# A change to a kernel

A Trainium2 kernel in raw Bass. Each change is traced through the code before it is run; then its result is given, and at the end why.

## The inputs

The reference program's inputs, by name, type and shape:

~~~text
L0_attn_x: float32 [4, 512, 128]
L0_attn_Wq: float32 [128, 128]
L0_attn_Wk: float32 [128, 128]
L0_attn_Wv: float32 [128, 128]
L0_attn_Wg: float32 [128, 128]
L0_attn_Wgk1: float32 [128, 16]
L0_attn_Wgk2: float32 [16, 128]
L0_attn_bgk2: float32 [128]
L0_attn_gamma: float32 [128]
L0_attn_beta: float32 [128]
L0_attn_Wout: float32 [128, 128]
L0_ffn_w1_w: float32 [512, 128]
L0_ffn_w1_s: float32 [512]
L0_ffn_w2_w: float32 [512, 128]
L0_ffn_w2_s: float32 [512]
L0_ffn_h1_w: float32 [512, 512]
L0_ffn_h1_s: float32 [512]
L0_ffn_h2_w: float32 [512, 512]
L0_ffn_h2_s: float32 [512]
L0_ffn_w3_w: float32 [128, 512]
L0_ffn_w3_s: float32 [128]
~~~

## The kernel

This version passes the check below. Parts that the changes do not touch are left out, as marked.

~~~python
from contextlib import ExitStack
import concourse.bass as bass
from concourse import mybir
P = 128
F32 = mybir.dt.float32
F32R = mybir.dt.float32r
ALU = mybir.AluOpType
ACT = mybir.ActivationFunctionType
EPS = 1e-5
GATE_SCALE = 1.0 / 16.0
SILU_SET, GELU_SET = "silu_and_others", "gelu_and_others"
def gla_ffn_kernel(nc, x, xT0, proj, gk1T, gk2, bias, cols, Wout, w12T, hT, w3T, out):
    B, L, HID = x.shape
    RANK = gk1T.shape[0]
    D_HID = w12T.shape[2]
    HEADS = 16
    DH = HID // HEADS
    TILES = L // P
    OB = D_HID // P
    assert HID == P and L == 512 and DH == 8 and OB == 4
    with ExitStack() as ctx:
        def sb(name, shape, dt=F32):
            return ctx.enter_context(nc.sbuf_tensor(name, shape, dt))
        def sem(name):
            return ctx.enter_context(nc.semaphore(name))
        def arena(name, nbytes, *tensors):
            base = -(-nc.sbuf_base // 32) * 32
            slab = sb(name, [P, nbytes // 4])
            return [nc.alloc_sbuf_tensor_at(n, shape, dt, offset=base + off) for n, shape, dt, off in tensors]
        ROW = L * 4
        x_hi, x_lo, f1_hi, f1_lo = arena(
            "place_f1", 2 * B * ROW, ("x_hi", [P, B, L], F32R, 0), ("x_lo", [P, B, L], F32R, B * ROW),
            ("f1_hi", [P, OB, L], F32R, 0), ("f1_lo", [P, OB, L], F32R, OB * ROW))
        h_raw, f2_hi, f2_lo = arena(
            "place_f2", 2 * OB * ROW, ("h_raw", [P, 2, OB, D_HID], F32, 0),
            ("f2_hi", [P, OB, L], F32R, 0), ("f2_lo", [P, OB, L], F32R, OB * ROW))
        w12_raw, w3_raw, out_tok = arena(
            "place_out", B * ROW, ("w12_raw", [P, 2, D_HID], F32, 0), ("w3_raw", [P, OB, HID], F32, 2 * ROW),
            ("out_tok", [P, B, TILES, HID], F32, 0))
        rep_f, xT0_raw, y = arena(
            "place_y", 4 * ROW, ("rep_f", [P, DH, P], F32, 0), ("xT0_raw", [P, L], F32, 3 * ROW), ("y", [P, 4, L], F32, 0))
        x_tok = sb("x_tok", [P, B, TILES, HID])
        proj_raw = sb("proj_raw", [P, 4, HID])
        proj_hi = sb("proj_hi", [P, 5, HID], F32R)
        proj_lo = sb("proj_lo", [P, 5, HID], F32R)
        wgk1T = sb("wgk1T", [RANK, HID])
        bias_row = sb("bias_row", [1, HID])
        bias_hi = sb("bias_hi", [1, HID], F32R)
        bias_lo = sb("bias_lo", [1, HID], F32R)
        wgk2 = sb("wgk2", [RANK, HID])
        wout = sb("wout", [P, HID])
        wout_beta = sb("wout_beta", [P, HID])
        VECS = 4 * OB + 3
# ... lines 54 to 58 left out
        h_hi = sb("h_hi", [P, 2, OB, D_HID], F32R)
        h_lo = sb("h_lo", [P, 2, OB, D_HID], F32R)
        w3_hi = sb("w3_hi", [P, OB, HID], F32R)
        w3_lo = sb("w3_lo", [P, OB, HID], F32R)
        ident = sb("ident", [P, P])
        center = sb("center", [P, P])
        rep = sb("rep", [P, DH, P], F32R)
        lo_sums = sb("lo_sums", [P, 6])
        lo_any = sb("lo_any", [P, 6])
        lo_flag = sb("lo_flag", [1, 1], mybir.dt.int32)
        ones = sb("ones", [P, 1])
        half_neg = sb("half_neg", [P, TILES])
        eps = sb("eps", [P, TILES])
        kv_tok = sb("kv_tok", [P, B, TILES, 2 * HID])
        q_hi = sb("q_hi", [P, B, L], F32R)
        q_lo = sb("q_lo", [P, B, L], F32R)
        silu_g = sb("silu_g", [P, B, L])
        z_a, x2_hi, x2_lo = arena(
            "place_x2", 2 * ROW, ("z_a", [P, 2, L], F32, 0), ("x2_hi", [P, L], F32R, 0), ("x2_lo", [P, L], F32R, ROW))
        gate = sb("gate", [P, B, L])
        u_tok = sb("u_tok", [P, TILES, DH, P])
        state = sb("state", [P, 3, L])
# ... lines 81 to 91 left out
        SLOTS = 3
# ... lines 93 to 100 left out
        A = [ctx.enter_context(nc.psum_tensor(f"att{i}", [P, L], F32)) for i in range(4)]
        F = [ctx.enter_context(nc.psum_tensor(f"ffn{i}", [P, L], F32)) for i in range(4)]
# ... lines 103 to 105 left out
        qg_w_loaded = sem("qg_w_loaded")
# ... lines 107 to 111 left out
        w12_loaded = sem("w12_loaded")
        h1_loaded = sem("h1_loaded")
        h2_loaded = sem("h2_loaded")
        w3_loaded = sem("w3_loaded")
        consts_zero = sem("consts_zero")
        consts_ready = sem("consts_ready")
        rep_ready = sem("rep_ready")
        ones_row_ready = sem("ones_row_ready")
        proj_hi_ready = sem("proj_hi_ready")
        proj_lo_ready = sem("proj_lo_ready")
        gk12_ready = sem("gk12_ready")
        w12_hi_loaded = sem("w12_hi_loaded")
        h1_hi_loaded = sem("h1_hi_loaded")
# ... lines 125 to 138 left out
        kv_copied = sem("kv_copied")
        z_ready = sem("z_ready")
        q_ready = sem("q_ready")
        g_ready = sem("g_ready")
        q_hi_ready = sem("q_hi_ready")
        q_lo_ready = sem("q_lo_ready")
# ... lines 145 to 148 left out
        z_log_ready = sem("z_log_ready")
# ... lines 150 to 152 left out
        q_rep_ready = sem("q_rep_ready")
        scanned = sem("scanned")
        y_ready = sem("y_ready")
# ... lines 156 to 200 left out
        out_rows = out.rearrange("b (j p) c -> b p j c", p=P)
        def tile(j):
            return slice(j * P, (j + 1) * P)
        def flat(t):
            return t.rearrange("p a d -> p (a d)")
# ... lines 206 to 211 left out
        WG = len(weight_groups)
        ALL_BLOCKS = [(layer, o) for layer in range(3) for o in range(OB)]
        ON_POOL = [(0, 0), (0, 1), (0, 2), (1, 0), (1, 1)]
        ON_DVE = [n for n in ALL_BLOCKS if n not in ON_POOL]
        hidden = ((f1_hi, f1_lo), (f2_hi, f2_lo), (f1_hi, f1_lo))
        def rested(b, layer, o):
            side, order = (pool_rested, ON_POOL) if (layer, o) in ON_POOL else (dve_rested, ON_DVE)
            return side, len(order) * b + order.index((layer, o)) + 1
        def out_bank(layer, o):
            return F[((2 * o + 1) % 4, o, (o + 2) % 4)[layer]]
        def full_block(layer, o):
            if (layer, o) not in ON_POOL:
                return out_bank(layer, o)[:]
            return full[:, o % SLOTS]
        W3_BANK, Y_BANK = F[2], A[0]
        def q_bank(b, k):
            first_row = isinstance(b, int) and b == 0
            return A[k % 2 if first_row else 1 - k % 2]
        HALVES = (slice(0, L // 2), slice(L // 2, L))
        LAST_W3 = (F[2], F[3])
        LAST_Y = (A[0], A[1])
        X_BANK = (None, F[0], F[1], F[2])
        Z_BANK = (A[3], F[3], F[0], F[1])
        KV_BANKS = ((A[1], A[2]), (F[3], F[2]), (F[3], F[2]), (F[3], F[2]))
        Q_BANK = (A[0], F[0], F[0], F[0])
        G_BANK = (F[1], F[2], F[3], F[0])
        U_ON_DVE, LATER_U_ON_DVE = (2, 3), 1
        block = ctx.enter_context(nc.Block())
        @block.sync
        def _(sp):
            sp.dma_start(xT0_raw[:], xT0).then_inc(xT0_loaded, 16)
            sp.dma_start(proj_raw[:, 0:2], proj[:, 0:2]).then_inc(kv_w_loaded, 16)
            sp.dma_start(wgk1T[:], gk1T).then_inc(gk_loaded, 16)
            sp.dma_start(wgk2[:], gk2).then_inc(gk_loaded, 16)
            sp.dma_start(bias_row[:], bias).then_inc(gk_loaded, 16)
            sp.dma_start(proj_raw[:, 2:4], proj[:, 2:4]).then_inc(qg_w_loaded, 16)
            sp.dma_start(x_tok[:, 1], x_rows[1]).then_inc(x_loaded[1], 16)
            sp.dma_start(w12_raw[:], w12T).then_inc(w12_loaded, 16)
            for b in range(2, B):
                sp.dma_start(x_tok[:, b], x_rows[b]).then_inc(x_loaded[b], 16)
            sp.dma_start(h_raw[:, 0], hT[:, 0]).then_inc(h1_loaded, 16)
            sp.dma_start(vec_cols[:], cols).then_inc(vecs_loaded, 16)
            sp.dma_start(wout[:], Wout).then_inc(wout_loaded, 16)
            sp.dma_start(h_raw[:, 1], hT[:, 1]).then_inc(h2_loaded, 16)
            sp.dma_start(w3_raw[:], w3T).then_inc(w3_loaded, 16)
            sp.dma_start(x_tok[:, 0], x_rows[0]).then_inc(x_loaded[0], 16)
            def store_out(b):
                sp.wait_ge(out_ready, TILES * (b + 1) + 1)
                sp.dma_start(out_rows[b], out_tok[:, b]).then_inc(out_stored, 16)
            with sp.Fori(0, B - 1) as b:
                store_out(b)
            for h in range(2):
                pair = slice(2 * h, 2 * h + 2)
                sp.wait_ge(out_ready, TILES * (B - 1) + 2 * (h + 1) + 1)
                sp.dma_start(out_rows[B - 1][:, pair], out_tok[:, B - 1, pair]).then_inc(out_stored, 16)
            sp.wait_ge(out_stored, 16 * (B + 1))
        @block.gpsimd
        def _(pool):
            nc.gpsimd.memset(ident[:], 0.0).then_inc(consts_zero, 1)
            nc.gpsimd.memset(rep_f[:], 0.0).then_inc(consts_zero, 1)
            nc.gpsimd.memset(center[:], -1.0 / P).then_inc(consts_zero, 1)
            pool.wait_ge(consts_zero, 1)
            nc.gpsimd.affine_select(out=ident[:], in_=ident[:], compare_op=ALU.not_equal, fill=1.0, base=0,
                                    pattern=[[-1, P]], channel_multiplier=1).then_inc(consts_ready, 1)
            nc.gpsimd.memset(ones_row[:].bitcast(F32), 1.0).then_inc(ones_row_ready, 1)
            pool.wait_ge(consts_zero, 2)
            rep_v = rep_f[:].rearrange("p k (h v) -> p k h v", v=DH)
            nc.gpsimd.affine_select(out=rep_v, in_=rep_v, compare_op=ALU.not_equal, fill=1.0, base=0,
                                    pattern=[[-1, DH], [-DH, HEADS], [0, DH]],
                                    channel_multiplier=1).then_inc(consts_ready, 1)
            nc.gpsimd.memset(half_neg[:], -0.5).then_inc(consts_ready, 1)
            nc.gpsimd.memset(eps[:], EPS).then_inc(consts_ready, 1)
            nc.gpsimd.memset(ones[:], 1.0).then_inc(consts_ready, 1)
            pool.wait_ge(consts_zero, 3)
            nc.gpsimd.affine_select(out=center[:], in_=center[:], compare_op=ALU.not_equal, fill=1.0 - 1.0 / P, base=0,
                                    pattern=[[-1, P]], channel_multiplier=1).then_inc(consts_ready, 1)
            pool.wait_ge(consts_ready, 6)
            def outer_products(b, tiles):
                for j in tiles:
                    if j == 0:
                        if not (isinstance(b, int) and b == 0):
                            pool.wait_ge(uT_ready, DH * b)
                    pool.wait_ge(kv_copied, 2 * b + j // 2 + 1)
                    k_b = kv_tok[:, b, j, 0:HID].rearrange("p (h k) -> p k h", k=DH)
                    v_b = kv_tok[:, b, j, HID:2 * HID].rearrange("p (h v) -> p h v", v=DH)
                    nc.gpsimd.tensor_tensor(
                        u_tok[:, j].rearrange("p k (h v) -> p k h v", v=DH),
                        v_b.unsqueeze(1).to_broadcast([P, DH, HEADS, DH]),
                        k_b.unsqueeze(3).to_broadcast([P, DH, HEADS, DH]), ALU.mult).then_inc(u_ready, 1)
            def sum_over_k(b, ks):
                for k in ks:
                    pool.wait_ge(y_ready, DH * b + k + 1)
                    if k == 1:
                        if not (isinstance(b, int) and b == 0):
                            pool.wait_ge(oT_ready, b)
                        first = y[:, 0]
                    else:
                        pool.wait_ge(summed, (DH - 3) * b + k - 1)
                        first = o_acc[:]
                    nc.gpsimd.tensor_tensor(o_acc[:], first, y[:, k % 4], ALU.add).then_inc(summed, 1)
            def rstd_of(b, var, var_ready, rstd, rstd_ready):
                pool.wait_ge(var_ready, b + 1)
                nc.gpsimd.tensor_tensor(rstd[:], var[:], half_neg[:], ALU.pow).then_inc(rstd_ready, 1)
            def o_rstd_of(b):
                rstd_of(b, o_var, o_var_ready, o_rstd, o_rstd_ready)
            def r_rstd_of(b):
                rstd_of(b, r_var, r_var_ready, r_rstd, r_rstd_ready)
            def e_rstd_of(b):
                rstd_of(b, e_var, e_var_ready, e_rstd, e_rstd_ready)
                pool.wait_ge(e_rstd_ready, b + 1)
                pool.wait_ge(e_minus_ready, b + 1)
                pool.wait_ge(out_ready, TILES * b + 1)
                nc.gpsimd.tensor_tensor(e_shift[:], e_minus[:], e_rstd[:], ALU.mult).then_inc(e_shift_ready, 1)
            def rest(b, layer, o):
                if layer == 0:
                    pool.wait_ge(f1_hi_ready, OB * b + o + 1)
                    pool.wait_ge(f1_ready, OB * b + o + 1)
                else:
                    pool.wait_ge(gelu_ready, 2 * OB * b + OB * (layer - 1) + o + 1)
                hi, lo = hidden[layer]
                nc.gpsimd.tensor_tensor(lo[:, o], full_block(layer, o), hi[:, o].bitcast(F32),
                                        ALU.subtract).then_inc(pool_rested, 1)
            def weight_lo(n):
                raw, hi, lo, (raw_loaded, hi_loaded) = weight_groups[n]
                pool.wait_ge(raw_loaded, 16)
                pool.wait_ge(hi_loaded, 16)
                nc.gpsimd.tensor_tensor(lo, raw, hi.bitcast(F32), ALU.subtract).then_inc(wT_lo_ready, 1)
# ... lines 339 to 385 left out
            for h in range(2):
                pair = slice(2 * h, 2 * h + 2)
                pool.wait_ge(e_var_ready, B + h)
                nc.gpsimd.tensor_tensor(e_rstd[:, pair], e_var[:, pair], half_neg[:, pair],
                                        ALU.pow).then_inc(e_rstd_ready, 1)
                pool.wait_ge(e_rstd_ready, B + h)
                pool.wait_ge(e_minus_ready, B + h)
                pool.wait_ge(out_ready, TILES * (B - 1) + 1)
                nc.gpsimd.tensor_tensor(e_shift[:, pair], e_minus[:, pair], e_rstd[:, pair],
                                        ALU.mult).then_inc(e_shift_ready, 1)
        @block.tensor
        def _(pe):
            def three_passes(ps, wh, wl, mh, ml, start=True, stop=True, before_lo=None):
                nc.tensor.matmul(ps, wh, mh, start=start, stop=False)
                nc.tensor.matmul(ps, wl, mh, start=False, stop=False)
                if before_lo is not None:
                    pe.wait_ge(*before_lo)
                return nc.tensor.matmul(ps, wh, ml, start=False, stop=stop)
            def transpose_x(b):
                pe.wait_ge(x_loaded[b], 16)
                for j in range(TILES):
                    last = nc.tensor.transpose(X_BANK[b][:, tile(j)], x_tok[:, b, j, :], ident[:])
                last.then_inc(xT_ready, 1)
            def project_kv(b):
                if b == 0:
                    pe.wait_ge(x_hi_ready, 1)
                    pe.wait_ge(x_lo_ready, 1)
                    pe.wait_ge(proj_lo_ready, 1)
                kv_h = proj_hi[:, 0:2, :].rearrange("p n c -> p (n c)")
                kv_l = proj_lo[:, 0:2, :].rearrange("p n c -> p (n c)")
                for pair in range(2):
                    if b == 1:
                        pe.wait_ge(*((z_log_ready, 2), (x_lo_ready, 4))[pair])
                    elif b >= 2:
                        pe.wait_ge(kv_copied, 2 * (b - 1) + pair + 1)
                    for half in range(2):
                        t = tile(2 * pair + half)
                        ps = KV_BANKS[b][pair][:, half * 2 * HID:(half + 1) * 2 * HID]
                        nc.tensor.matmul(ps, x_hi[:, b, t], kv_h, start=True, stop=False)
                        nc.tensor.matmul(ps, x_hi[:, b, t], kv_l, start=False, stop=False)
                        last = nc.tensor.matmul(ps, x_lo[:, b, t], kv_h, start=False, stop=True)
                    last.then_inc(kv_ready, 1)
            def project(b, n, bank, ready):
                three_passes(bank[:], proj_hi[:, n], proj_lo[:, n], x_hi[:, b], x_lo[:, b]).then_inc(ready, 1)
            def project_z(b):
                pe.wait_ge(proj_lo_ready, 2)
                pe.wait_ge(x_lo_ready, b + 1)
                pe.wait_ge(bias_hi_ready, 1)
                pe.wait_ge(ones_row_ready, 1)
                pe.wait_ge(bias_lo_ready, 1)
                bank = Z_BANK[b][:]
                nc.tensor.matmul(bank, bias_hi[:], ones_row[:], start=True, stop=False)
                nc.tensor.matmul(bank, bias_lo[:], ones_row[:], start=False, stop=False)
                three_passes(bank, proj_hi[:, 4], proj_lo[:, 4], x_hi[:, b], x_lo[:, b],
                             start=False).then_inc(z_ready, 1)
            def project_q(b):
                pe.wait_ge(proj_lo_ready, 3)
                if b == 1:
                    pe.wait_ge(z_log_ready, 3)
                elif b >= 2:
                    pe.wait_ge(q_lo_ready, b)
                project(b, 2, Q_BANK[b], q_ready)
            def project_g(b):
                pe.wait_ge(*((z_log_ready, 4), (kv_copied, 2 * B), (kv_copied, 2 * B - 1), (q_lo_ready, B))[b])
                project(b, 3, G_BANK[b], g_ready)
            def replicate_q(b, k):
                if k == 0:
                    if isinstance(b, int) and b == 0:
                        pe.wait_ge(q_lo_ready, 1)
                    else:
                        pe.wait_ge(x2_lo_ready, b)
                elif k == 1:
                    if isinstance(b, int) and b == 0:
                        pe.wait_ge(kv_copied, 1)
                    else:
                        pe.wait_ge(x2_ready, TILES * b)
                        pe.wait_ge(e_sum_ready, b)
                else:
                    pe.wait_ge(y_ready, DH * b + k - 1)
                nc.tensor.matmul(q_bank(b, k)[:], rep[:, k], q_hi[:, b], start=True, stop=False)
                nc.tensor.matmul(q_bank(b, k)[:], rep[:, k], q_lo[:, b], start=False, stop=True).then_inc(q_rep_ready, 1)
            def transpose_u(b, k):
                if k == 0:
                    pe.wait_ge(u_ready, TILES * (b + 1))
                    if not (isinstance(b, int) and b == 0):
                        pe.wait_ge(o_stats_ready, TILES * b)
                elif k == 1:
                    if isinstance(b, int) and b == 0:
                        pe.wait_ge(z_log_ready, 1)
                    else:
                        pe.wait_ge(gated, b)
                else:
                    pe.wait_ge(scanned, DH * b + k - 1)
                for j in range(TILES):
                    last = nc.tensor.transpose(A[2 + k % 2][:, tile(j)], u_tok[:, j, k], ident[:])
                last.then_inc(uT_ready, 1)
            def transpose_o(b):
                pe.wait_ge(o_ready, b + 1)
                for j in range(TILES):
                    last = nc.tensor.transpose(A[2][:, tile(j)], o_acc[:, tile(j)], ident[:])
                last.then_inc(oT_ready, 1)
            def center_o(b):
                pe.wait_ge(o_ready, b + 1)
                nc.tensor.matmul(A[3][:], center[:], o_acc[:], start=True, stop=True).then_inc(centered, 1)
            def project_beta(b):
                pe.wait_ge(silu_g_ready, b + 1)
                pe.wait_ge(wout_beta_ready, 1)
                for j in range(TILES):
                    last = nc.tensor.matmul(G_BANK[b][:, tile(j)], silu_g[:, b, tile(j)], wout_beta[:],
                                            start=True, stop=True)
                last.then_inc(beta_part_ready, 1)
            def project_out(b):
                pe.wait_ge(gated, b + 1)
                for j in range(TILES):
                    last = nc.tensor.matmul(A[0][:, tile(j)], og[:, tile(j)], wout[:], start=True, stop=True)
                last.then_inc(r_ready, 1)
            def transpose_x2(b):
                for j in range(TILES):
                    pe.wait_ge(x2_ready, TILES * b + j + 1)
                    last = nc.tensor.transpose(A[1][:, tile(j)], x2[:, j], ident[:])
                last.then_inc(x2T_ready, 1)
# ... lines 507 to 565 left out
            def ffn_out_rest(b):
                for c in range(OB):
                    pe.wait_ge(*rested(b, 2, c))
                    last = nc.tensor.matmul(W3_BANK[:], w3_hi[:, c], f1_lo[:, c], start=False, stop=(c == OB - 1))
                last.then_inc(w3_ready, 1)
# ... lines 571 to 589 left out
            def transpose_y(b):
                pe.wait_ge(yT_ready, b + 2)
                for j in range(TILES):
                    last = nc.tensor.transpose(Y_BANK[:, tile(j)], yT[:, tile(j)], ident[:])
                last.then_inc(y_tok_ready, 1)
            def count_lo():
                pe.wait_ge(lo_any_ready, 1)
                pe.wait_ge(y_ready, DH)
                for n in range(WG):
                    last = nc.tensor.matmul(A[1][0:1, 0:1], lo_any[:, n:n + 1], ones[:], start=(n == 0),
                                            stop=(n == WG - 1))
                last.then_inc(lo_count_ready, 1)
            def first_layer(b, f, with_lo, follows):
                if follows:
# ... lines 604 to 660 left out
                        ffn_hidden_rest(B - 1, layer, o)
                last_out(with_lo)
            pe.wait_ge(gk_loaded, 48)
            nc.tensor.matmul(A[3][:, P:2 * P], wgk1T[:], wgk2[:], start=True, stop=True).then_inc(gk12_ready, 1)
            project_kv(0)
            project_z(0)
            project_q(0)
            pe.wait_ge(consts_ready, 1)
            transpose_x(1)
            transpose_u(0, 0)
            transpose_u(0, 1)
            pe.wait_ge(rep_ready, 1)
            replicate_q(0, 0)
            replicate_q(0, 1)
            transpose_x(2)
            project_z(1)
            transpose_u(0, 2)
            replicate_q(0, 2)
            transpose_x(3)
            for k in range(3, DH):
                transpose_u(0, k)
                replicate_q(0, k)
                if k == 3:
                    project_z(2)
                elif k == 4:
                    project_z(3)
                elif k == 5:
                    project_kv(1)
                    project_q(1)
                elif k == 6:
                    project_kv(2)
            project_q(2)
            project_g(0)
            project_kv(3)
            transpose_o(0)
            center_o(0)
            project_beta(0)
            project_q(3)
            project_g(1)
            project_g(2)
            project_out(0)
            project_g(3)
            project_beta(1)
            project_beta(2)
# ... lines 705 to 713 left out
        def _(act):
            def round_x(b):
                if b == 0:
                    act.wait_ge(xT0_loaded, 16)
                    nc.scalar.copy(x_hi[:, 0], xT0_raw[:]).then_inc(x_hi_ready, 1)
                else:
                    act.wait_ge(xT_ready, b)
                    nc.scalar.copy(x_hi[:, b], X_BANK[b][:]).then_inc(x_hi_ready, 1)
            def copy_kv(b):
                for pair in range(2):
                    act.wait_ge(kv_ready, 2 * b + pair + 1)
                    nc.scalar.copy(kv_tok[:, b, 2 * pair:2 * pair + 2, :].rearrange("p j c -> p (j c)"),
                                   KV_BANKS[b][pair][:]).then_inc(kv_copied, 1)
            def round_q(b):
                act.wait_ge(q_ready, b + 1)
                nc.scalar.copy(q_hi[:, b], Q_BANK[b][:]).then_inc(q_hi_ready, 1)
            def log_part(b):
                act.wait_ge(z_ready, b + 1)
                if b >= 2:
                    act.wait_ge(z_log_ready, b - 1)
                z = z_a[:, b % 2]
                nc.scalar.activation(z, Z_BANK[b][:], ACT.Abs).then_inc(z_abs_ready, 1)
                act.wait_ge(z_abs_ready, b + 1)
                nc.scalar.activation(z, z, ACT.Exp, scale=-1.0).then_inc(z_exp_ready, 1)
                act.wait_ge(z_exp_ready, b + 1)
                nc.scalar.activation(z, z, ACT.Ln, bias=1.0).then_inc(z_ln_ready, 1)
            def gates(b):
                act.wait_ge(z_log_ready, b + 1)
                nc.scalar.activation(gate[:, b], gate[:, b], ACT.Exp, scale=GATE_SCALE).then_inc(gate_ready, 1)
            def silu_of_g(b):
                act.wait_ge(g_ready, b + 1)
                nc.scalar.activation(silu_g[:, b], G_BANK[b][:], ACT.Silu).then_inc(silu_g_ready, 1)
            def fold_beta():
                act.wait_ge(wout_loaded, 16)
                act.wait_ge(vecs_loaded, 16)
                nc.scalar.activation(wout_beta[:], wout[:], ACT.Identity, scale=beta_col).then_inc(wout_beta_ready, 1)
            def keep_x2(b):
                act.wait_ge(x2_ready, TILES * (b + 1))
                nc.scalar.copy(x_tok[:, b], x2[:]).then_inc(x2_kept, 1)
            def round_x2(b):
                act.wait_ge(x2T_ready, b + 1)
                if not (isinstance(b, int) and b == 0):
                    act.wait_ge(b_ready, OB * b)
                nc.scalar.copy(x2_hi[:], A[1][:]).then_inc(x2_hi_ready, 1)
            def ffn_silu(b, o):
                act.wait_ge(a_ready, OB * b + o + 1)
# ... lines 760 to 765 left out
            def ffn_round(b, o):
                act.wait_ge(f1_ready, OB * b + o + 1)
                nc.scalar.copy(f1_hi[:, o], full_block(0, o)).then_inc(f1_hi_ready, 1)
            def ffn_gelu(b, layer, o):
                n = 2 * OB * b + OB * (layer - 1) + o + 1
# ... lines 771 to 779 left out
            def scale_y(b):
                act.wait_ge(w3_ready, b + 1)
                nc.scalar.activation(yT[:], W3_BANK[:], ACT.Identity, scale=w3_col).then_inc(yT_ready, 1)
# ... lines 783 to 788 left out
            def sum_lo(n):
                scratch = full[:, 0:2].rearrange("p n t -> p (n t)")
                _, _, lo, _ = weight_groups[n]
                act.wait_ge(wT_lo_ready, n + 1)
                if n >= 1:
                    act.wait_ge(lo_summed, n)
                nc.scalar.activation(scratch[:, 0:lo.shape[1]], lo.bitcast(F32), ACT.Abs,
                                     accum_out=lo_sums[:, n:n + 1]).then_inc(lo_summed, 1)
# ... lines 797 to 816 left out
                first_layer(a, f, out_too)
            nc.scalar.preload_act_table_set("natural_log_exp_and_others")
            round_x(0)
            act.wait_ge(kv_w_loaded, 16)
            nc.scalar.copy(proj_hi[:, 0:2], proj_raw[:, 0:2]).then_inc(proj_hi_ready, 1)
            act.wait_ge(gk12_ready, 1)
            nc.scalar.copy(proj_hi[:, 4], A[3][:, P:2 * P]).then_inc(proj_hi_ready, 1)
            act.wait_ge(gk_loaded, 48)
            nc.scalar.copy(bias_hi[:], bias_row[:]).then_inc(bias_hi_ready, 1)
            act.wait_ge(qg_w_loaded, 16)
            nc.scalar.copy(proj_hi[:, 2:4], proj_raw[:, 2:4]).then_inc(proj_hi_ready, 1)
            act.wait_ge(consts_ready, 6)
            nc.scalar.copy(rep[:], rep_f[:]).then_inc(rep_ready, 1)
            copy_kv(0)
            log_part(0)
            round_q(0)
            round_x(1)
            gates(0)
            round_x(2)
            log_part(1)
            round_x(3)
            gates(1)
            log_part(2)
            log_part(3)
            gates(2)
            sum_lo(0)
            copy_kv(1)
            round_q(1)
            gates(3)
            copy_kv(2)
            round_q(2)
            sum_lo(1)
            copy_kv(3)
            nc.scalar.preload_act_table_set(SILU_SET)
            silu_of_g(0)
            fold_beta()
            sum_lo(2)
            sum_lo(3)
            round_q(3)
            sum_lo(4)
            silu_of_g(1)
            silu_of_g(2)
            sum_lo(5)
            silu_of_g(3)
            round_x2(0)
# ... lines 862 to 877 left out
            for h, half in enumerate(HALVES):
                act.wait_ge(w3_ready, B + h)
                nc.scalar.activation(yT[:, half], LAST_W3[h][:, half], ACT.Identity, scale=w3_col).then_inc(yT_ready, 1)
            for h in range(2):
                act.wait_ge(e_rstd_ready, B + h)
# ... lines 883 to 887 left out
        def _(dve):
            def rest_of_x(b):
                dve.wait_ge(x_hi_ready, b + 1)
                raw = xT0_raw if b == 0 else X_BANK[b]
                nc.vector.tensor_tensor(x_lo[:, b], raw[:], x_hi[:, b].bitcast(F32),
                                        ALU.subtract).then_inc(x_lo_ready, 1)
            def outer_product(b, j):
                dve.wait_ge(kv_copied, 2 * b + j // 2 + 1)
                if not (isinstance(b, int) and b == 0):
                    dve.wait_ge(uT_ready, DH * b)
                k_b = kv_tok[:, b, j, 0:HID].rearrange("p (h k) -> p k h", k=DH)
                v_b = kv_tok[:, b, j, HID:2 * HID].rearrange("p (h v) -> p h v", v=DH)
                nc.vector.tensor_tensor(
                    u_tok[:, j].rearrange("p k (h v) -> p k h v", v=DH),
                    v_b.unsqueeze(1).to_broadcast([P, DH, HEADS, DH]),
                    k_b.unsqueeze(3).to_broadcast([P, DH, HEADS, DH]), ALU.mult).then_inc(u_ready, 1)
            def log_gate(b):
                dve.wait_ge(z_ln_ready, b + 1)
                nc.vector.scalar_tensor_tensor(gate[:, b], Z_BANK[b][:], 0.0, z_a[:, b % 2], ALU.min,
                                               ALU.subtract).then_inc(z_log_ready, 1)
            def rest_of_q(b):
                dve.wait_ge(q_hi_ready, b + 1)
                nc.vector.tensor_tensor(q_lo[:, b], Q_BANK[b][:], q_hi[:, b].bitcast(F32),
                                        ALU.subtract).then_inc(q_lo_ready, 1)
            def scan(b, k):
                dve.wait_ge(uT_ready, DH * b + k + 1)
                if k == 0:
                    dve.wait_ge(gate_ready, b + 1)
                if k >= 3:
                    dve.wait_ge(y_ready, DH * b + k - 2)
                elif not (isinstance(b, int) and b == 0):
                    dve.wait_ge(y_ready, DH * b)
                nc.vector.tensor_tensor_scan(state[:, k % 3], gate[:, b], A[2 + k % 2][:], 0.0,
                                             ALU.mult, ALU.add).then_inc(scanned, 1)
            def read_out(b, k):
                dve.wait_ge(q_rep_ready, DH * b + k + 1)
                dve.wait_ge(scanned, DH * b + k + 1)
                if k >= 4:
                    dve.wait_ge(summed, (DH - 3) * b + max(k - 4, 1))
                elif not (isinstance(b, int) and b == 0):
                    dve.wait_ge(summed, (DH - 3) * b)
                    dve.wait_ge(o_ready, b)
                nc.vector.tensor_tensor(y[:, k % 4], q_bank(b, k)[:], state[:, k % 3], ALU.mult).then_inc(y_ready, 1)
            def last_sums(b):
                dve.wait_ge(y_ready, DH * (b + 1))
                nc.vector.tensor_tensor(y[:, 3], y[:, 2], y[:, 3], ALU.add).then_inc(pair_ready, 1)
                dve.wait_ge(summed, (DH - 3) * (b + 1))
                dve.wait_ge(pair_ready, b + 1)
                nc.vector.tensor_tensor(o_acc[:], o_acc[:], y[:, 3], ALU.add).then_inc(o_ready, 1)
            def token_stats(b, bank, stats, stats_ready):
                for j in range(TILES):
                    nc.vector.bn_stats(stats[:, j], bank[:, tile(j)]).then_inc(stats_ready, 1)
            def mean_and_variance(b, stats, stats_ready, mv, mv_ready, var, var_ready):
                dve.wait_ge(stats_ready, TILES * (b + 1))
# ... lines 942 to 945 left out
                nc.vector.tensor_tensor(var[:], mv[:, :, 1], eps[:], ALU.add).then_inc(var_ready, 1)
            def normalise(dst, dst_ready, bank, mv, rstd):
                for j in range(TILES):
                    nc.vector.tensor_scalar(dst[:, j], bank[:, tile(j)], mv[:, j, 0:1], rstd[:, j:j + 1],
                                            ALU.subtract, ALU.mult).then_inc(dst_ready, 1)
            def o_token_stats(b):
                dve.wait_ge(oT_ready, b + 1)
                token_stats(b, A[2], o_stats, o_stats_ready)
            def o_mean_and_variance(b):
                mean_and_variance(b, o_stats, o_stats_ready, o_mv, o_mv_ready, o_var, o_var_ready)
            def add_beta_part(b):
                dve.wait_ge(beta_part_ready, b + 1)
                dve.wait_ge(x_loaded[b], 16)
                row = x_tok[:, b].rearrange("p j c -> p (j c)")
                nc.vector.tensor_tensor(row, G_BANK[b][:], row, ALU.add).then_inc(beta_part_added, 1)
            def apply_gate(b):
                dve.wait_ge(centered, b + 1)
                if isinstance(b, int) and b == 0:
                    dve.wait_ge(silu_g_ready, 1)
                if not (isinstance(b, int) and b == 0):
                    dve.wait_ge(r_ready, b)
                nc.vector.scalar_tensor_tensor(og[:], A[3][:], gamma_col, silu_g[:, b], ALU.mult,
                                               ALU.mult).then_inc(gated, 1)
            def add_x(b):
                dve.wait_ge(r_ready, b + 1)
                dve.wait_ge(o_rstd_ready, b + 1)
                if isinstance(b, int) and b == 0:
                    dve.wait_ge(beta_part_added, 1)
                for j in range(TILES):
                    nc.vector.scalar_tensor_tensor(A[0][:, tile(j)], A[0][:, tile(j)], o_rstd[:, j:j + 1],
                                                   x_tok[:, b, j], ALU.mult, ALU.add).then_inc(x1_ready, 1)
                dve.wait_ge(x1_ready, TILES * (b + 1))
                token_stats(b, A[0], r_stats, r_stats_ready)
                mean_and_variance(b, r_stats, r_stats_ready, r_mv, r_mv_ready, r_var, r_var_ready)
# ... lines 980 to 985 left out
            def rest_of_x2(b):
                dve.wait_ge(x2_hi_ready, b + 1)
                nc.vector.tensor_tensor(x2_lo[:], A[1][:], x2_hi[:].bitcast(F32), ALU.subtract).then_inc(x2_lo_ready, 1)
# ... lines 989 to 1004 left out
            def add_x2(b):
                dve.wait_ge(y_tok_ready, b + 1)
                dve.wait_ge(x2_kept, b + 1)
                nc.vector.tensor_tensor(out_tok[:, b].rearrange("p j c -> p (j c)"), Y_BANK[:],
                                        x_tok[:, b].rearrange("p j c -> p (j c)"), ALU.add).then_inc(e_sum_ready, 1)
            def e_statistics(b):
                dve.wait_ge(e_sum_ready, b + 2)
                dve.sem_inc(stats_seen, 1)
                token_stats(b, out_tok[:, b].rearrange("p j c -> p (j c)"), e_stats, e_stats_ready)
            def e_mean_and_variance(b):
                mean_and_variance(b, e_stats, e_stats_ready, e_mv, e_mv_ready, e_var, e_var_ready)
                nc.vector.tensor_scalar(e_minus[:], e_mv[:, :, 0], -1.0, 1.0, ALU.mult,
                                        ALU.mult).then_inc(e_minus_ready, 1)
# ... lines 1018 to 1070 left out
            dve.sem_inc(yT_ready, 1)
            rest_of_x(0)
            dve.wait_ge(proj_hi_ready, 1)
            nc.vector.tensor_tensor(proj_lo[:, 0:2], proj_raw[:, 0:2], proj_hi[:, 0:2].bitcast(F32),
                                    ALU.subtract).then_inc(proj_lo_ready, 1)
            dve.wait_ge(proj_hi_ready, 2)
            nc.vector.tensor_tensor(proj_lo[:, 4], A[3][:, P:2 * P], proj_hi[:, 4].bitcast(F32),
                                    ALU.subtract).then_inc(proj_lo_ready, 1)
            dve.wait_ge(bias_hi_ready, 1)
            nc.vector.tensor_tensor(bias_lo[:], bias_row[:], bias_hi[:].bitcast(F32),
                                    ALU.subtract).then_inc(bias_lo_ready, 1)
            outer_product(0, U_ON_DVE[0])
            dve.wait_ge(proj_hi_ready, 3)
            nc.vector.tensor_tensor(proj_lo[:, 2:4], proj_raw[:, 2:4], proj_hi[:, 2:4].bitcast(F32),
                                    ALU.subtract).then_inc(proj_lo_ready, 1)
            outer_product(0, U_ON_DVE[1])
            log_gate(0)
            rest_of_q(0)
            rest_of_x(1)
            scan(0, 0)
            scan(0, 1)
            read_out(0, 0)
            rest_of_x(2)
            read_out(0, 1)
            scan(0, 2)
            rest_of_x(3)
            scan(0, 3)
            read_out(0, 2)
            log_gate(1)
            scan(0, 4)
            read_out(0, 3)
            scan(0, 5)
            read_out(0, 4)
            log_gate(2)
            scan(0, 6)
            read_out(0, 5)
            log_gate(3)
            rest_of_q(1)
            scan(0, 7)
            read_out(0, 6)
            read_out(0, 7)
            last_sums(0)
            rest_of_q(2)
            o_token_stats(0)
            o_mean_and_variance(0)
            apply_gate(0)
            rest_of_q(3)
            add_beta_part(0)
            add_x(0)
            dve.wait_ge(lo_summed, WG)
            nc.vector.tensor_scalar(lo_any[:], lo_sums[:], 0.0, 1.0, ALU.not_equal, ALU.mult).then_inc(lo_any_ready, 1)
            x2_normalise(0)
            flag_lo()
# ... lines 1124 to 1164 left out
def laid_out(inputs):
    import numpy as np
    get = {k.split("_", 1)[1]: np.asarray(v) for k, v in inputs.items()}
    D_HID, HID = get["ffn_w1_w"].shape
    OB = D_HID // HID
    x = get["attn_x"]
    proj = np.stack([get[f"attn_{n}"] for n in ("Wk", "Wv", "Wq", "Wg")], axis=1)
    cols = [get[f"ffn_{n}"].reshape(OB, HID) for n in ("w1_s", "w2_s", "h1_s", "h2_s")]
    cols += [get[n].reshape(1, HID) for n in ("ffn_w3_s", "attn_gamma", "attn_beta")]
    hT = [get[f"ffn_{n}"].T.reshape(OB, HID, D_HID) for n in ("h1_w", "h2_w")]
    laid = {
        "x": x, "xT0": x[0].T, "proj": proj, "gk1T": get["attn_Wgk1"].T, "gk2": get["attn_Wgk2"],
        "bias": get["attn_bgk2"].reshape(1, HID), "cols": np.concatenate(cols, axis=0).T,
# ... lines 1178 to 1182 left out
def kernel(**inputs):
# ... lines 1184 to 1187 left out
    args = [nc.dram_tensor(n, a.shape, mybir.dt.from_np(a.dtype), kind="ExternalInput").ap()
            for n, a in arrays.items()]
    out = nc.dram_tensor("out_0", inputs['L0_attn_x'].shape, F32, kind="ExternalOutput").ap()
# ... lines 1191 to 1194 left out
~~~

## The check

Each version is built for the chip and then run in the instruction-level simulator with its race detector on. The run must end, and the outputs must be finite and agree with the reference within bounds. A version can fail by a data race, a semaphore race, a deadlock, NaN or inf, wrong values, a read of memory that it has not written, or a refusal by the build. The simulator fills memory that was never written with NaN and refuses most reads of bytes that still belong to an earlier tile.

## Change 1, to the kernel above

~~~diff
--- before.py
+++ after.py
@@ -38,11 +38,11 @@
             "place_out", B * ROW, ("w12_raw", [P, 2, D_HID], F32, 0), ("w3_raw", [P, OB, HID], F32, 2 * ROW),
             ("out_tok", [P, B, TILES, HID], F32, 0))
         rep_f, xT0_raw, y = arena(
-            "place_y", 4 * ROW, ("rep_f", [P, DH, P], F32, 0), ("xT0_raw", [P, L], F32, 3 * ROW), ("y", [P, 4, L], F32, 0))
+            "place_y", 4 * ROW, ("rep_f", [P, DH // 2, P], F32, 0), ("xT0_raw", [P, L], F32, 3 * ROW), ("y", [P, 4, L], F32, 0))
         x_tok = sb("x_tok", [P, B, TILES, HID])
-        proj_raw = sb("proj_raw", [P, 4, HID])
-        proj_hi = sb("proj_hi", [P, 5, HID], F32R)
-        proj_lo = sb("proj_lo", [P, 5, HID], F32R)
+        proj_raw = sb("proj_raw", [P, 5, HID])
+        proj_hi = sb("proj_hi", [P, 6, HID], F32R)
+        proj_lo = sb("proj_lo", [P, 6, HID], F32R)
         wgk1T = sb("wgk1T", [RANK, HID])
         bias_row = sb("bias_row", [1, HID])
         bias_hi = sb("bias_hi", [1, HID], F32R)
@@ -62,7 +62,7 @@
         w3_lo = sb("w3_lo", [P, OB, HID], F32R)
         ident = sb("ident", [P, P])
         center = sb("center", [P, P])
-        rep = sb("rep", [P, DH, P], F32R)
+        rep = sb("rep", [P, DH // 2, P], F32R)
         lo_sums = sb("lo_sums", [P, 6])
         lo_any = sb("lo_any", [P, 6])
         lo_flag = sb("lo_flag", [1, 1], mybir.dt.int32)
@@ -70,8 +70,7 @@
         half_neg = sb("half_neg", [P, TILES])
         eps = sb("eps", [P, TILES])
         kv_tok = sb("kv_tok", [P, B, TILES, 2 * HID])
-        q_hi = sb("q_hi", [P, B, L], F32R)
-        q_lo = sb("q_lo", [P, B, L], F32R)
+        q_both = sb("q_both", [P, 2, B, L], F32R)
         silu_g = sb("silu_g", [P, B, L])
         z_a, x2_hi, x2_lo = arena(
             "place_x2", 2 * ROW, ("z_a", [P, 2, L], F32, 0), ("x2_hi", [P, L], F32R, 0), ("x2_lo", [P, L], F32R, ROW))
@@ -115,6 +114,7 @@
         w3_loaded = sem("w3_loaded")
         consts_zero = sem("consts_zero")
         consts_ready = sem("consts_ready")
+        rep_half = sem("rep_half")
         rep_ready = sem("rep_ready")
         ones_row_ready = sem("ones_row_ready")
         proj_hi_ready = sem("proj_hi_ready")
@@ -233,7 +233,7 @@
         X_BANK = (None, F[0], F[1], F[2])
         Z_BANK = (A[3], F[3], F[0], F[1])
         KV_BANKS = ((A[1], A[2]), (F[3], F[2]), (F[3], F[2]), (F[3], F[2]))
-        Q_BANK = (A[0], F[0], F[0], F[0])
+        Q_JOBS = ((A[0], F[3]), (F[0], F[1]), (F[0], A[1]), (F[0], A[1]))
         G_BANK = (F[1], F[2], F[3], F[0])
         U_ON_DVE, LATER_U_ON_DVE = (2, 3), 1
         block = ctx.enter_context(nc.Block())
@@ -244,7 +244,7 @@
             sp.dma_start(wgk1T[:], gk1T).then_inc(gk_loaded, 16)
             sp.dma_start(wgk2[:], gk2).then_inc(gk_loaded, 16)
             sp.dma_start(bias_row[:], bias).then_inc(gk_loaded, 16)
-            sp.dma_start(proj_raw[:, 2:4], proj[:, 2:4]).then_inc(qg_w_loaded, 16)
+            sp.dma_start(proj_raw[:, 2:5], proj[:, 2:5]).then_inc(qg_w_loaded, 16)
             sp.dma_start(x_tok[:, 1], x_rows[1]).then_inc(x_loaded[1], 16)
             sp.dma_start(w12_raw[:], w12T).then_inc(w12_loaded, 16)
             for b in range(2, B):
@@ -277,7 +277,11 @@
             pool.wait_ge(consts_zero, 2)
             rep_v = rep_f[:].rearrange("p k (h v) -> p k h v", v=DH)
             nc.gpsimd.affine_select(out=rep_v, in_=rep_v, compare_op=ALU.not_equal, fill=1.0, base=0,
-                                    pattern=[[-1, DH], [-DH, HEADS], [0, DH]],
+                                    pattern=[[-1, DH // 2], [-(DH // 2), HEADS], [0, DH]],
+                                    channel_multiplier=1).then_inc(rep_half, 1)
+            pool.wait_ge(rep_half, 1)
+            nc.gpsimd.affine_select(out=rep_v, in_=rep_v, compare_op=ALU.not_equal, fill=1.0, base=-P // 2,
+                                    pattern=[[-1, DH // 2], [-(DH // 2), HEADS], [0, DH]],
                                     channel_multiplier=1).then_inc(consts_ready, 1)
             nc.gpsimd.memset(half_neg[:], -0.5).then_inc(consts_ready, 1)
             nc.gpsimd.memset(eps[:], EPS).then_inc(consts_ready, 1)
@@ -433,21 +437,28 @@
                 pe.wait_ge(bias_hi_ready, 1)
                 pe.wait_ge(ones_row_ready, 1)
                 pe.wait_ge(bias_lo_ready, 1)
+                if b == 1:
+                    pe.wait_ge(q_lo_ready, 2)
                 bank = Z_BANK[b][:]
                 nc.tensor.matmul(bank, bias_hi[:], ones_row[:], start=True, stop=False)
                 nc.tensor.matmul(bank, bias_lo[:], ones_row[:], start=False, stop=False)
-                three_passes(bank, proj_hi[:, 4], proj_lo[:, 4], x_hi[:, b], x_lo[:, b],
+                three_passes(bank, proj_hi[:, 5], proj_lo[:, 5], x_hi[:, b], x_lo[:, b],
                              start=False).then_inc(z_ready, 1)
-            def project_q(b):
+            def project_q(b, half):
                 pe.wait_ge(proj_lo_ready, 3)
                 if b == 1:
-                    pe.wait_ge(z_log_ready, 3)
+                    pe.wait_ge(z_log_ready, 3 + half)
+                elif b >= 2 and half == 0:
+                    pe.wait_ge(q_lo_ready, 2 * b - 1)
                 elif b >= 2:
-                    pe.wait_ge(q_lo_ready, b)
-                project(b, 2, Q_BANK[b], q_ready)
+                    pe.wait_ge(*((y_ready, DH) if b == 2 else (q_lo_ready, 2 * b)))
+                project(b, 2 + half, Q_JOBS[b][half], q_ready)
             def project_g(b):
-                pe.wait_ge(*((z_log_ready, 4), (kv_copied, 2 * B), (kv_copied, 2 * B - 1), (q_lo_ready, B))[b])
-                project(b, 3, G_BANK[b], g_ready)
+                if b == 0:
+                    pe.wait_ge(q_lo_ready, 4)
+                else:
+                    pe.wait_ge(*((kv_copied, 2 * B), (kv_copied, 2 * B - 1), (q_lo_ready, 2 * B - 1))[b - 1])
+                project(b, 4, G_BANK[b], g_ready)
             def replicate_q(b, k):
                 if k == 0:
                     if isinstance(b, int) and b == 0:
@@ -462,8 +473,11 @@
                         pe.wait_ge(e_sum_ready, b)
                 else:
                     pe.wait_ge(y_ready, DH * b + k - 1)
-                nc.tensor.matmul(q_bank(b, k)[:], rep[:, k], q_hi[:, b], start=True, stop=False)
-                nc.tensor.matmul(q_bank(b, k)[:], rep[:, k], q_lo[:, b], start=False, stop=True).then_inc(q_rep_ready, 1)
+                if k == DH // 2 and isinstance(b, int) and b == 0:
+                    pe.wait_ge(q_lo_ready, 2)
+                half, n = k // (DH // 2), k % (DH // 2)
+                nc.tensor.matmul(q_bank(b, k)[:], rep[:, n], q_both[:, half, b], start=True,
+                                 stop=True).then_inc(q_rep_ready, 1)
             def transpose_u(b, k):
                 if k == 0:
                     pe.wait_ge(u_ready, TILES * (b + 1))
@@ -594,7 +608,7 @@
                 last.then_inc(y_tok_ready, 1)
             def count_lo():
                 pe.wait_ge(lo_any_ready, 1)
-                pe.wait_ge(y_ready, DH)
+                pe.wait_ge(q_lo_ready, 2 * B)
                 for n in range(WG):
                     last = nc.tensor.matmul(A[1][0:1, 0:1], lo_any[:, n:n + 1], ones[:], start=(n == 0),
                                             stop=(n == WG - 1))
@@ -664,13 +678,14 @@
             nc.tensor.matmul(A[3][:, P:2 * P], wgk1T[:], wgk2[:], start=True, stop=True).then_inc(gk12_ready, 1)
             project_kv(0)
             project_z(0)
-            project_q(0)
+            project_q(0, 0)
             pe.wait_ge(consts_ready, 1)
             transpose_x(1)
             transpose_u(0, 0)
             transpose_u(0, 1)
             pe.wait_ge(rep_ready, 1)
             replicate_q(0, 0)
+            project_q(0, 1)
             replicate_q(0, 1)
             transpose_x(2)
             project_z(1)
@@ -686,16 +701,19 @@
                     project_z(3)
                 elif k == 5:
                     project_kv(1)
-                    project_q(1)
+                    project_q(1, 0)
+                    project_q(1, 1)
                 elif k == 6:
                     project_kv(2)
-            project_q(2)
+            project_q(2, 0)
             project_g(0)
             project_kv(3)
+            project_q(2, 1)
             transpose_o(0)
             center_o(0)
             project_beta(0)
-            project_q(3)
+            project_q(3, 0)
+            project_q(3, 1)
             project_g(1)
             project_g(2)
             project_out(0)
@@ -724,9 +742,9 @@
                     act.wait_ge(kv_ready, 2 * b + pair + 1)
                     nc.scalar.copy(kv_tok[:, b, 2 * pair:2 * pair + 2, :].rearrange("p j c -> p (j c)"),
                                    KV_BANKS[b][pair][:]).then_inc(kv_copied, 1)
-            def round_q(b):
-                act.wait_ge(q_ready, b + 1)
-                nc.scalar.copy(q_hi[:, b], Q_BANK[b][:]).then_inc(q_hi_ready, 1)
+            def round_q(b, half):
+                act.wait_ge(q_ready, 2 * b + half + 1)
+                nc.scalar.copy(q_both[:, half, b], Q_JOBS[b][half][:]).then_inc(q_hi_ready, 1)
             def log_part(b):
                 act.wait_ge(z_ready, b + 1)
                 if b >= 2:
@@ -820,18 +838,19 @@
             act.wait_ge(kv_w_loaded, 16)
             nc.scalar.copy(proj_hi[:, 0:2], proj_raw[:, 0:2]).then_inc(proj_hi_ready, 1)
             act.wait_ge(gk12_ready, 1)
-            nc.scalar.copy(proj_hi[:, 4], A[3][:, P:2 * P]).then_inc(proj_hi_ready, 1)
+            nc.scalar.copy(proj_hi[:, 5], A[3][:, P:2 * P]).then_inc(proj_hi_ready, 1)
             act.wait_ge(gk_loaded, 48)
             nc.scalar.copy(bias_hi[:], bias_row[:]).then_inc(bias_hi_ready, 1)
             act.wait_ge(qg_w_loaded, 16)
-            nc.scalar.copy(proj_hi[:, 2:4], proj_raw[:, 2:4]).then_inc(proj_hi_ready, 1)
+            nc.scalar.copy(proj_hi[:, 2:5], proj_raw[:, 2:5]).then_inc(proj_hi_ready, 1)
             act.wait_ge(consts_ready, 6)
             nc.scalar.copy(rep[:], rep_f[:]).then_inc(rep_ready, 1)
             copy_kv(0)
             log_part(0)
-            round_q(0)
+            round_q(0, 0)
             round_x(1)
             gates(0)
+            round_q(0, 1)
             round_x(2)
             log_part(1)
             round_x(3)
@@ -841,18 +860,21 @@
             gates(2)
             sum_lo(0)
             copy_kv(1)
-            round_q(1)
+            round_q(1, 0)
+            round_q(1, 1)
             gates(3)
             copy_kv(2)
-            round_q(2)
+            round_q(2, 0)
             sum_lo(1)
             copy_kv(3)
             nc.scalar.preload_act_table_set(SILU_SET)
             silu_of_g(0)
             fold_beta()
+            round_q(2, 1)
             sum_lo(2)
             sum_lo(3)
-            round_q(3)
+            round_q(3, 0)
+            round_q(3, 1)
             sum_lo(4)
             silu_of_g(1)
             silu_of_g(2)
@@ -905,9 +927,10 @@
                 dve.wait_ge(z_ln_ready, b + 1)
                 nc.vector.scalar_tensor_tensor(gate[:, b], Z_BANK[b][:], 0.0, z_a[:, b % 2], ALU.min,
                                                ALU.subtract).then_inc(z_log_ready, 1)
-            def rest_of_q(b):
-                dve.wait_ge(q_hi_ready, b + 1)
-                nc.vector.tensor_tensor(q_lo[:, b], Q_BANK[b][:], q_hi[:, b].bitcast(F32),
+            def rest_of_q(b, half):
+                dve.wait_ge(q_hi_ready, 2 * b + half + 1)
+                low = q_both[P // 2:P, half, b]
+                nc.vector.tensor_tensor(low, Q_JOBS[b][half][P // 2:P], low.bitcast(F32),
                                         ALU.subtract).then_inc(q_lo_ready, 1)
             def scan(b, k):
                 dve.wait_ge(uT_ready, DH * b + k + 1)
@@ -1074,22 +1097,23 @@
             nc.vector.tensor_tensor(proj_lo[:, 0:2], proj_raw[:, 0:2], proj_hi[:, 0:2].bitcast(F32),
                                     ALU.subtract).then_inc(proj_lo_ready, 1)
             dve.wait_ge(proj_hi_ready, 2)
-            nc.vector.tensor_tensor(proj_lo[:, 4], A[3][:, P:2 * P], proj_hi[:, 4].bitcast(F32),
+            nc.vector.tensor_tensor(proj_lo[:, 5], A[3][:, P:2 * P], proj_hi[:, 5].bitcast(F32),
                                     ALU.subtract).then_inc(proj_lo_ready, 1)
             dve.wait_ge(bias_hi_ready, 1)
             nc.vector.tensor_tensor(bias_lo[:], bias_row[:], bias_hi[:].bitcast(F32),
                                     ALU.subtract).then_inc(bias_lo_ready, 1)
             outer_product(0, U_ON_DVE[0])
             dve.wait_ge(proj_hi_ready, 3)
-            nc.vector.tensor_tensor(proj_lo[:, 2:4], proj_raw[:, 2:4], proj_hi[:, 2:4].bitcast(F32),
+            nc.vector.tensor_tensor(proj_lo[:, 2:5], proj_raw[:, 2:5], proj_hi[:, 2:5].bitcast(F32),
                                     ALU.subtract).then_inc(proj_lo_ready, 1)
             outer_product(0, U_ON_DVE[1])
             log_gate(0)
-            rest_of_q(0)
+            rest_of_q(0, 0)
             rest_of_x(1)
             scan(0, 0)
             scan(0, 1)
             read_out(0, 0)
+            rest_of_q(0, 1)
             rest_of_x(2)
             read_out(0, 1)
             scan(0, 2)
@@ -1105,16 +1129,19 @@
             scan(0, 6)
             read_out(0, 5)
             log_gate(3)
-            rest_of_q(1)
+            rest_of_q(1, 0)
+            rest_of_q(1, 1)
             scan(0, 7)
             read_out(0, 6)
             read_out(0, 7)
             last_sums(0)
-            rest_of_q(2)
+            rest_of_q(2, 0)
             o_token_stats(0)
             o_mean_and_variance(0)
             apply_gate(0)
-            rest_of_q(3)
+            rest_of_q(2, 1)
+            rest_of_q(3, 0)
+            rest_of_q(3, 1)
             add_beta_part(0)
             add_x(0)
             dve.wait_ge(lo_summed, WG)
@@ -1168,7 +1195,10 @@
     D_HID, HID = get["ffn_w1_w"].shape
     OB = D_HID // HID
     x = get["attn_x"]
-    proj = np.stack([get[f"attn_{n}"] for n in ("Wk", "Wv", "Wq", "Wg")], axis=1)
+    heads, depth = 16, HID // 16
+    channels = np.arange(HID).reshape(heads, 2, depth // 2).transpose(1, 0, 2).reshape(2, HID // 2)
+    q_cols = [get["attn_Wq"][:, np.tile(channels[half], 2)] for half in range(2)]
+    proj = np.stack([get["attn_Wk"], get["attn_Wv"], *q_cols, get["attn_Wg"]], axis=1)
     cols = [get[f"ffn_{n}"].reshape(OB, HID) for n in ("w1_s", "w2_s", "h1_s", "h2_s")]
     cols += [get[n].reshape(1, HID) for n in ("ffn_w3_s", "attn_gamma", "attn_beta")]
     hT = [get[f"ffn_{n}"].T.reshape(OB, HID, D_HID) for n in ("h1_w", "h2_w")]
~~~

### Trace

**Step 1. The hunks, in order.**
- Arena `place_y`: `rep_f` goes from 8 to 4 slices. `proj_raw` gets 5 slices, `proj_hi` and `proj_lo` get 6.
- `rep` is halved. `q_hi`/`q_lo` are replaced by `q_both` [P, 2, B, L]. Semaphore `rep_half` is new.
- `Q_BANK` becomes `Q_JOBS = ((A0,F3),(F0,F1),(F0,A1),(F0,A1))`.
- SP loads `proj[:, 2:5]`.
- Pool builds `rep_f` with two `affine_select`s.
- PE: `project_z` reads slot 5 and gains a wait for b == 1. `project_q(b, half)` has new waits. `project_g` uses slot 4. `replicate_q` is one matmul. `count_lo` has a new wait. The call order gains half calls.
- ACT: `round_q(b, half)` and slots 2:5 and 5.
- DVE: `rest_of_q(b, half)` on partitions 64 to 127, and a new call order.
- Host: `proj` is stacked from Wk, Wv, two Wq selections, Wg.

**Step 2. Space and slots.** `q_both` takes 2*4*512*4 = 16384 B, the same as `q_hi` plus `q_lo`. The three proj tensors add 512 B each, and `rep` gives back 2048 B, so the net is a saving of 512 B. `rep_f` ends at 2048 B, below `xT0_raw` at 6144 B. Slots 0:2 are K and V, 2 and 3 are q, 4 is g, 5 is the gate product. ACT and DVE both write 0:2, 5 and 2:5, and `project_z` reads 5. Every slot read has a writer.

**Step 3. Does `rep` select the right channels?** The first select puts 1 at p = n + 4h, with n in 0..3 and h in 0..15, so p is 0..63. The second has `base=-P // 2` = -64, so p = 64 + n + 4h. The host gives `channels[half][4h+n]` = 8h + 4*half + n, tiled twice. For k = 4*half + n the matmul sums row 4h+n (hi) and row 64+4h+n (lo) of channel 8h+k. The values are right. The second select reads the first one's output after `pool.wait_ge(rep_half, 1)`. `consts_ready` still reaches 6: ident, rep, half_neg, eps, ones, center.

**Step 4. Is `rest_of_q` legal?** It has one PSUM input and one SBUF input, both starting at partition 64, with output to SBUF in place at the same positions. The Trainium skill's PSUM page forbids two PSUM tensor inputs for VectorE; here there is one. `q_hi_ready` orders it behind the ACT copy of that half. The `replicate_q` reads of `q_both[:, 0, 0]` wait on `q_lo_ready` 1, and k = 4 waits on 2. Closed.

**Step 5. F3 on the first row.** `project_q(0, 1)` writes F3 before `project_z(1)` does. `project_z(1)` now has `pe.wait_ge(q_lo_ready, 2)`. The second increment comes from `rest_of_q(0, 1)`, which follows `round_q(0, 1)`. Could this block? PE reaches it after `replicate_q(0, 0)`, `project_q(0, 1)`, `replicate_q(0, 1)` and `transpose_x(2)`. DVE needs scan(0,0), scan(0,1) and read_out(0,0) first, which need `uT_ready` 2 and `q_rep_ready` 1, both earlier on PE. ACT needs `gates(0)`, which needs `z_log_ready` 1, and that comes from `log_gate(0)`. No cycle here.

**Step 6. The middle of the first row on PE.** For each k from 3, `transpose_u(0, k)` and `replicate_q(0, k)` come first, then the extras. After k = 3 comes `project_z(2)` on F0, after `x_lo_ready` 3. After k = 4 comes `project_z(3)` on F1, after `x_lo_ready` 4. DVE does `rest_of_x(2)` and `rest_of_x(3)` before scan(0,3), so neither blocks.

**Step 7. k = 5.** PE issues `transpose_u(0, 5)` (the sixth `uT_ready`), `replicate_q(0, 5)`, then:
- `project_kv(1)`: waits `z_log_ready` 2 and `x_lo_ready` 4.
- `project_q(1, 0)`: `pe.wait_ge(z_log_ready, 3 + half)` = 3.
- `project_q(1, 1)`: the same line, = 4, because F1 holds Z of row 3.

Can DVE deliver `z_log_ready` 4 while PE stands there? The printed increments come from `log_gate` alone, one each. `transpose_u(0, 1)` waits for 1 before reusing A3 and `project_kv(1)` waits for 2 before reusing F3, which fits one per call with no offset. Value 4 is therefore `log_gate(3)`.

The DVE list reads `scan(0, 5)`, `read_out(0, 4)`, `log_gate(2)`, `scan(0, 6)`, `read_out(0, 5)`, `log_gate(3)`, `rest_of_q(1, 0)`.

`log_gate(2)` gives 3, so `project_q(1, 0)` proceeds. Next, `scan(0, 6)` has `dve.wait_ge(uT_ready, DH * b + k + 1)` = 7. The seventh `uT_ready` is `transpose_u(0, 6)`. That call is in the k = 6 trip of the PE loop, behind `project_q(1, 1)` of the k = 5 trip.

**Step 8. Is the cycle closed?** PE stands at `z_log_ready >= 4` with `uT_ready` at 6. DVE stands at `uT_ready >= 7` with `z_log_ready` at 3. A wait holds its engine's stream, so neither passes. Only `transpose_u` increments `uT_ready` in the printed code, and all of its calls are on PE. ACT cannot help: it can run `log_part(3)` and raise `z_ln_ready` to 4, but the z_log increment sits on the DVE instruction. Before the change, the k = 5 trip asked only for 3, which `log_gate(2)` meets ahead of `scan(0, 6)`; the wait for 4 was in `project_g(0)`, after the k loop. The hang is certain on every schedule.

**Step 9. Remaining places, briefly.** `project_q(2, 0)` waits `q_lo_ready` 3 for F0. `project_g(0)` waits 4 for F1, which implies `log_gate(3)` as well. `project_q(2, 1)` on A1 waits `y_ready` 8, the last read of A1 in row 0. `project_q(3, 0)` waits 5 and `project_q(3, 1)` waits 6. `count_lo` waits 8 before overwriting A1. `project_g(3)` on F0 waits 7, which is `rest_of_q(3, 0)`. These orders hold on paper, but all of them lie beyond the stop. The left-out bodies of `x2_normalise`, `first_layer` and others also come later.

**Step 10. Forecast.** No race, unwritten read or illegal operand was found ahead of k = 5. The one fault is the two-engine cycle: PE at `project_q(1, 1)` waiting for `log_gate(3)`, and DVE at `scan(0, 6)` waiting for `transpose_u(0, 6)`. The run should stop in a deadlock during the first row.

Verdict before the run: it deadlocks (chance of passing: 2 in 100).

### Result

The version deadlocked.

~~~text
DeadlockException: Deadlock detected!
simulate(): machine quiescent with 45 timeline(s) still parked — deadlock:
  core 0 I-177: parked on SemWait { wait: SyncWait { sync_type: semaphore, id: 156, ant_name: Some("y_ready"), wait_mode: sem_ge_imm, wait_value: Some(6), wait_reg: None }, receive_overhead_ns: 8 }
  core 0 I-2606: parked on SemWait { wait: SyncWait { sync_type: semaphore, id: 142, ant_name: Some("q_ready"), wait_mode: sem_ge_imm, wait_value: Some(4), wait_reg: None }, receive_overhead_ns: 8 }
  core 0 I-2999: parked on SemWait { wait: SyncWait { sync_type: semaphore, id: 153, ant_name: Some("uT_ready"), wait_mode: sem_ge_imm, wait_value: Some(7), wait_reg: None }, receive_overhead_ns: 11 }
  core 0 I-3620: parked on SemWait { wait: SyncWait { sync_type: semaphore, id: 199, ant_name: Some("out_ready"), wait_mode: sem_ge_reg, wait_value: None, wait_reg: Some("SP_tmp_95") }, receive_overhead_ns: 0 }
  core 0 I-545: parked on SemWait { wait: SyncWait { sync_type: semaphore, id: 150, ant_name: Some("z_log_ready"), wait_mode: sem_ge_imm, wait_value: Some(4), wait_reg: None }, receive_overhead_ns: 29 }
[cut]
~~~

## Trying a fix

Step 8's cycle: `I-545` is PE at `z_log_ready` 4, `I-2999` DVE at `uT_ready` 7; `I-2606`, ACT at `q_ready` 4, only follows. With DVE's order kept, `project_q(1, 1)` must come after `transpose_u(0, 6)`; its wait protects F1, so the call moves and the count stays.

~~~diff
--- before.py
+++ after.py
@@ -703,6 +703,6 @@
                     project_kv(1)
                     project_q(1, 0)
+                elif k == 6:
                     project_q(1, 1)
-                elif k == 6:
                     project_kv(2)
             project_q(2, 0)
~~~

`transpose_u(0, 6)` now lets `scan(0, 6)` and then `log_gate(3)` run before PE needs `z_log_ready` 4. `rest_of_q(1, 1)` still gets its input before `scan(0, 7)`, and `project_kv(2)` needs only `copy_kv(1)`, which comes earlier on ACT. The order of `q_ready` increments and all counts are unchanged. The risk is a second fault behind the first, in the later half projections, the left-out row loop or the numerics; the printed waits look sound. Chance of passing: 86 in 100.

The patched version passed the check.

The run confirms that the cycle is gone and that nothing it hid fails the check; the patched version was not run on a chip. The patch cures the fault, keeps every part of the change and adds no wait. It gives up only the earlier place of `project_q(1, 1)` on PE. By the code, the place after `project_kv(2)` in the same trip would also do; no run tested it.

## Why change 1 failed

The rule comes from the code: each engine's stream stops at an unmet wait, so an instruction that supplies a count must not stand behind one that needs later work of the waiting engine.

Before the change, the wait that protects F1 was in `project_g(0)`, after the k loop, with every `transpose_u` of the row ahead of it.

A chip would hang too: the Trainium skill's page on debugging hangs lists an unsatisfiable set of semaphore waits as a cause.

The trace in hindsight. The forecast was right, and steps 7 and 8 decided it. Recounted: the 512 B saving, the channel map 8h + k, `consts_ready` 6, and the `q_lo_ready` values 3 to 8 of step 9 agree with the code. The first result settles that no unseen line raises `z_log_ready` or `uT_ready` in time. The pass of the patched version settles, in the simulator only, the orders of step 9 beyond the stop and the values of the new layout. Step 7 inferred from waits that `log_gate` alone increments `z_log_ready`, and step 8 took only printed calls for `uT_ready`.

To carry over. When a job is split and its second half gets a higher semaphore threshold, find the instruction that supplies that value and check that nothing ahead of it on its engine waits, directly or through other engines, for something issued behind that wait on the waiting engine.
